# Transformer layer: layernorm, top-two routed experts, causal attention, residual sum

A Trainium2 kernel in raw Bass, and a series of changes to it. Each change is traced through the code, then its result is given.

The kernel normalises the tokens, routes each one to two of eight experts, runs the experts, and then computes attention and adds input, attention and expert rows into `out`. The attention phase walks 64 units (batch times head pair) of 20 steps; each engine runs its own Python-unrolled list of these steps, and hand-written semaphore counters order the engines. PE fills three shared PSUM banks `W0` to `W2` with small pieces such as `p0`, `xn`, `t601` or `o3`, and ACT and DVE read them back; `Pieces` numbers the pieces unit by unit for the counters `filled`, `act` and `dve`. For the later query rows, DVE transposes 32x32 blocks into `sq`, and `place` on the sync engine copies 16 strips per unit and group into `wide`, counted by `placed`. PE's `values` waits for those strips before it multiplies them with the value vectors, and `store` sends finished rows out once `dve` has counted their `o` piece.

## The inputs

The reference program's inputs, by name, type and shape:

~~~text
L0_attn_x: float32 [8, 1024, 256]
L0_attn_w_qkv: float32 [256, 16, 192]
L0_attn_w_out: float32 [16, 64, 256]
L0_ffn_wg: float32 [256, 8]
L0_ffn_w1: float32 [8, 256, 1024]
L0_ffn_b1: float32 [8, 1024]
L0_ffn_w2: float32 [8, 1024, 256]
L0_ffn_b2: float32 [8, 256]
~~~

## The kernel

This version passes the check below. Parts that the changes do not touch are left out, as marked.

~~~python
from contextlib import ExitStack
import numpy as np
import concourse.bass as bass
from concourse import mybir
F32, F32R, BF16 = mybir.dt.float32, mybir.dt.float32r, mybir.dt.bfloat16
U32 = mybir.dt.uint32
ALU, ACT, AX = mybir.AluOpType, mybir.ActivationFunctionType, mybir.AxisListType
P = 128
BATCH, SEQ, MODEL = 8, 1024, 256
TOKENS = BATCH * SEQ
TILES = TOKENS // P
MC = MODEL // P
HEADS, HDIM = 16, 64
PAIRS = HEADS // 2
QT = SEQ // P
EXPERTS, TOPK, HIDDEN = 8, 2, 1024
CAP = TOPK * TOKENS // EXPERTS
SLOTS = EXPERTS * CAP
HC = HIDDEN // P
EPS = 1e-5
QSCALE = HDIM ** -0.5
MASKED = -0.7 * 3.3895314e38
class Count:
    def __init__(self, sem, per, start=0):
        self.sem, self.per, self.start = sem, per, start
    def at(self, n, k):
        return n * self.per + (self.start + k)
def apart(eng, sem):
    eng.sem_inc(sem, 1)
def constants(nc, ctx):
    t = {}
    for name, dt in (("ident", F32), ("below", BF16), ("ones", BF16)):
        t[name] = ctx.enter_context(nc.sbuf_tensor(name, [P, P], dt))
    with ExitStack() as tmp:
        s_set, s_done = (tmp.enter_context(nc.semaphore(n)) for n in ("s_const_set", "s_const"))
# ... lines 36 to 47 left out
def layernorm_and_router(nc, k, x, wg, xn_dram, logits):
    UT = 4
    UNITS = TILES // UT
    CU = 2
    CT = CU * UT
    COLS = P // UT
    xv = x.rearrange("b s m -> (b s) m").rearrange("(u t p) m -> u p t m", t=UT, p=P)
    xnv = xn_dram.rearrange("(u t p) m -> u p t m", t=UT, p=P)
    with ExitStack() as c:
        sb = lambda n, s, d=F32: c.enter_context(nc.sbuf_tensor(n, s, d))
        ps = lambda n, s: c.enter_context(nc.psum_tensor(n, s, F32))
        sem = lambda n: c.enter_context(nc.semaphore(n))
# ... lines 60 to 83 left out
        def normalise(e, u, tiles, done):
            for t in tiles:
                at = u * UT + t
                ins = e.tensor_scalar(xn4[u][:, t, :], x4[u][:, t, :], mv[:, at, 0:1], rstd[:, at:at + 1],
                                      ALU.subtract, ALU.mult)
            ins.then_inc(done.sem, 1)
# ... lines 90 to 102 left out
        def _(e):
            e.memset(eps[:], EPS).then_inc(s_eps, 1)
            e.memset(wg_sb[:], 0.0).then_inc(s_wz, 1)
            def statistics(u):
                e.wait_ge(s_in[u], 16)
                for t in range(UT):
                    ins = e.bn_stats(stats[:, u * UT + t, :], x4[u][:, t, :])
                ins.then_inc(stat.sem, 1)
            def aggregate(u):
                e.wait_ge(stat.sem, stat.at(u, 1))
                for t in range(u * UT, (u + 1) * UT):
                    ins = e.bn_aggr(mv[:, t, :], stats[:, t, :])
                if u % CU == CU - 1:
                    ins.then_inc(aggr.sem, 1)
            def invert(n):
# ... lines 118 to 122 left out
                e.wait_ge(refine.sem, refine.at(n, 2))
                e.scalar_tensor_tensor(sq[:], mv[:, ts, 1], EPS, sq[:], ALU.add, ALU.mult).then_inc(refine.sem, 1)
                e.wait_ge(refine.sem, refine.at(n, 3))
                e.tensor_scalar(sq[:], sq[:], -0.5, 1.5, ALU.mult, ALU.add).then_inc(refine.sem, 1)
                e.wait_ge(refine.sem, refine.at(n, 4))
                e.tensor_tensor(rstd[:, ts], guess[:], sq[:], ALU.mult).then_inc(refine.sem, 1)
                e.wait_ge(refine.sem, refine.at(n, 5))
            def finish(n):
                invert(n)
                for u in range(n * CU, (n + 1) * CU):
                    normalise(e, u, range(UT - 1), norm)
# ... lines 134 to 140 left out
        def _(e):
            for u in range(UNITS):
                e.wait_ge(refine.sem, refine.at(u // CU, 5))
                normalise(e, u, range(UT - 1, UT), normp)
# ... lines 145 to 147 left out
            def root_of(n):
                e.wait_ge(aggr.sem, aggr.at(n, 1))
                e.activation(root[:, of_pair(n)], mv[:, of_pair(n), 1], ACT.Sqrt, bias=eps[:, 0:1]).then_inc(rooted.sem, 1)
            def copy(u):
                e.wait_ge(turned.sem, turned.at(u, 1))
                for h in range(2):
                    ins = e.activation(xT[u % 2][:, 4 * h:4 * h + 4, :].rearrange("p a b -> p (a b)"), pT[u % 2][:, h, :], ACT.Copy)
                ins.then_inc(copied.sem, 1)
            def take(u):
                e.wait_ge(multiplied.sem, multiplied.at(u, 1))
                e.activation(lT[u % 2][:], pL[u % 2][:], ACT.Copy).then_inc(taken.sem, 1)
            def keep(u):
                e.wait_ge(back.sem, back.at(u, 1))
                e.activation(logits[:, u * UT:(u + 1) * UT, :], pG[u % 2][:, :, 0:EXPERTS], ACT.Copy).then_inc(kept.sem, 1)
# ... lines 162 to 195 left out
            def turn(u):
                e.wait_ge(taken.sem, taken.at(u, 1))
                if u >= 2:
                    e.wait_ge(kept.sem, kept.at(u - 2, 1))
                e.transpose(pG[u % 2][:].rearrange("p t c -> p (t c)"), lT[u % 2][:], k["ident"][:]).then_inc(back.sem, 1)
# ... lines 201 to 210 left out
def route(nc, k, logits, pick, slot_token, prefetch, biases, round_first):
    E = EXPERTS
    SLOT_TILES = SLOTS // P
    with ExitStack() as c:
        sb = lambda n, s, d=F32: c.enter_context(nc.sbuf_tensor(n, s, d))
        sem = lambda n: c.enter_context(nc.semaphore(n))
# ... lines 217 to 228 left out
        GT = 2
        GROUPS, MARKS, RING = TILES // GT, GT * TOPK, 4
# ... lines 231 to 236 left out
        pD, pN = (c.enter_context(nc.psum_tensor(n, [P, TOPK, E, TILES], F32)) for n in ("pD", "pN"))
        pS = c.enter_context(nc.psum_tensor("pS", [P, SLOT_TILES], F32))
# ... lines 239 to 248 left out
        def _(e):
            prefetch(e)
        @block.gpsimd
        def _(e):
            small = {"allow_small_or_imprecise_dtypes": True}
            e.iota(ramp[:], [[0, TILES], [-1, E]], base=E, channel_multiplier=0, **small).then_inc(s_iota, 1)
            e.iota(column[:], [[0, MARKS], [1, P]], base=0, channel_multiplier=0, **small)
            e.iota(token[:], [[P, TILES]], base=0, channel_multiplier=1, **small).then_inc(s_iota, 1)
            biases(e)
        @block.vector
        def _(e):
            done = [0]
            def chain(ins):
                done[0] += 1
                ins.then_inc(s_chain, 1)
                e.wait_ge(s_chain, done[0])
# ... lines 265 to 297 left out
            chain(e.tensor_tensor(pos[:], pos[:], val[:], ALU.mult))
            chain(e.scalar_tensor_tensor(col[:], down[:], -float(CAP), pos[:], ALU.mult, ALU.add))
            row = pick[:, :, 0:TOPK].rearrange("p t j -> p j t")
            chain(e.tensor_scalar(row, col[:], float(E * CAP), None, ALU.add))
            e.tensor_tensor(pick[:, :, TOPK:].bitcast(F32).rearrange("p t j -> p j t"), top[:], val[:], ALU.mult)
            e.tensor_scalar(part[0][:], row, P - 1, None, ALU.bitwise_and)
            chain(e.tensor_scalar(part[1][:], row, P.bit_length() - 1, None, ALU.logical_shift_right))
            e.tensor_copy(slot_low[:].rearrange("p t j -> p j t"), part[0][:])
            chain(e.tensor_copy(high[:], part[1][:]))
            chain(e.scalar_tensor_tensor(high[:], high[:], 1.0, val[:], ALU.add, ALU.mult))
            chain(e.tensor_scalar(slot_high[:].rearrange("p t j -> p j t"), high[:], 1.0, None, ALU.subtract))
            def marks(i, first):
# ... lines 310 to 346 left out
        def _(e):
# ... lines 348 to 353 left out
            ins.then_inc(s_cnt, 1)
            def add(i, first, last):
                for b in range(RING):
                    g = RING * i + b
# ... lines 358 to 362 left out
                    ins.then_inc(added.sem, 1)
            add(0, True, False)
            with e.Fori(1, GROUPS // RING - 1) as i:
                add(i, False, False)
            add(GROUPS // RING - 1, False, True)
def weight_loads(nc, ctx, w1, b1, w2):
    sb = lambda n, s, d=F32: ctx.enter_context(nc.sbuf_tensor(n, s, d))
    t = {"w1r": sb("w1r", [P, MC, HIDDEN]), "w2r": sb("w2r", [P, HC, MODEL]), "b1r": sb("b1r", [EXPERTS * HC, P]),
         "w1h0": sb("w1h0", [P, MC, HIDDEN], F32R), "w2h0": sb("w2h0", [P, HC, MODEL], F32R),
         "rows": ctx.enter_context(nc.sbuf_tensor("rows", [P, 1], U32)),
         **{n: ctx.enter_context(nc.semaphore(n)) for n in ("s_wload", "s_b1", "s_whi", "s_rows")}}
    def first(e):
        e.dma_start(t["w1r"][:], w1[0].rearrange("(c p) h -> p c h", p=P)).then_inc(t["s_wload"], 16)
        e.dma_start(t["w2r"][:], w2[0].rearrange("(c p) m -> p c m", p=P)).then_inc(t["s_wload"], 16)
    def round_first(e):
        e.wait_ge(t["s_wload"], 32)
        flat = lambda x: x[:].rearrange("p a b -> p (a b)")
        for j in (1, 2):
            e.activation(flat(t[f"w{j}h0"]), flat(t[f"w{j}r"]), ACT.Copy).then_inc(t["s_whi"], 1)
    def biases(e):
        e.iota(t["rows"][:], [[0, 1]], base=0, channel_multiplier=1).then_inc(t["s_rows"], 1)
        e.wait_ge(t["s_rows"], 1)
        e.indirect_dma_start(t["b1r"][:], None, b1.rearrange("e (h p) -> (e h) p", p=P),
                             bass.IndirectOffsetOnAxis(ap=t["rows"][0:EXPERTS * HC, 0:1], axis=0)).then_inc(t["s_b1"], 16)
    return t, first, biases, round_first
class Start:
    TILES = QT + 1
    def __init__(self, nc, ctx, w_qkv, xn_dram):
        sb = lambda n, s, d=F32: ctx.enter_context(nc.sbuf_tensor(n, s, d))
        sem = lambda n: ctx.enter_context(nc.semaphore(n))
# ... lines 393 to 435 left out
def experts(nc, k, xn_dram, slot_token, raw, w1, w2, b2, y_dram, start_of_next):
    GS = 512
    GROUPS = SLOTS // GS
    PER = CAP // GS
    GT = GS // P
    with ExitStack() as c:
        sb = lambda n, s, d=F32: c.enter_context(nc.sbuf_tensor(n, s, d))
        ps = lambda n, s: c.enter_context(nc.psum_tensor(n, s, F32))
        sem = lambda n: c.enter_context(nc.semaphore(n))
# ... lines 445 to 480 left out
        NE = EXPERTS // 2
        row = lambda v, e: v[bass.ds(e, 1)]
        def loop(eng, body):
            body(0, True, False)
            with eng.Fori(1, NE - 1) as i:
                body(i, False, False)
            body(NE - 1, False, True)
# ... lines 488 to 492 left out
            def load_w(x, q):
                e.dma_start(w1r[:], row(w1v, x).rearrange("e p c h -> (e p) c h")).then_inc(wload.sem, 16)
                e.dma_start(w2r[:], row(w2v, x).rearrange("e p c h -> (e p) c h")).then_inc(wload.sem, 16)
                e.dma_start(b2c[q][:], row(b2, x).to_broadcast([P, MODEL])).then_inc(wload.sem, 16)
# ... lines 497 to 542 left out
            def split(x, q):
                e.wait_ge(wload.sem, wload.at(x, 48))
                apart(e, s_apart[0])
                for raw, hi in ((w1r, w1h[q]), (w2r, w2h[q])):
                    e.tensor_scalar(hi[:].rearrange("p a b -> p (a b)"), raw[:].rearrange("p a b -> p (a b)"), 1.0, 1.0,
                                    ALU.mult, ALU.mult).then_inc(whi.sem, 1)
# ... lines 549 to 624 left out
            def rows(sg, q, first=False):
                e.wait_ge(tX.sem, tX.at(sg, 1))
                if not first:
                    e.wait_ge(fH.sem, fH.at(sg - 2, HC))
                for m in range(MC):
                    ins = e.activation(xh[q][:, m, :], pX[m][:], ACT.Copy)
                ins.then_inc(xhi.sem, 1)
# ... lines 632 to 656 left out
        def _(e):
            def rows(sg, q):
                e.wait_ge(xhi.sem, xhi.at(sg, 1))
                for m in range(MC):
                    ins = e.tensor_tensor(xl[q][:, m, :], pX[m][:], xh[q][:, m, :].bitcast(F32), ALU.subtract)
                ins.then_inc(xlo.sem, 1)
            def split(x, q, j):
                raw, hi, lo = ((w1r, w1h[q], w1l[q]), (w2r, w2h[q], w2l[q]))[j]
                e.wait_ge(whi.sem, whi.at(x, j + 1))
                e.tensor_tensor(lo[:], raw[:], hi[:].bitcast(F32), ALU.subtract).then_inc(wlo.sem, 1)
            def down(sg, par, t, first):
# ... lines 668 to 670 left out
                if first and t == 0:
                    e.wait_ge(wload.sem, wload.at(0, 48))
                e.tensor_tensor(yb[t][:], pY[t % 2][:], b2c[par][:], ALU.add).then_inc(yv.sem, 1)
            split(0, 0, 0)
            split(0, 0, 1)
# ... lines 676 to 695 left out
def attention_and_sum(nc, k, x, xn_dram, w_qkv, w_out, pick, y_dram, out, start):
    UNITS = BATCH * PAIRS
    HALF = 512
    HT = HALF // P
    GQ = 2 * P
    GROUPS = SEQ // GQ
    AHEAD = Start.TILES
    VW = 4 * HDIM
    BL = 32
    QUARTERS = P // BL
    ROUNDS = [(3, 2), (4, 1), (5, 0), (6,), (7,)]
    SUB, RING = 4, 3
    STEPS = SUB * len(ROUNDS)
    ORDER = [(i, h) for rows in ROUNDS for i in rows for h in range(2)]
    SCALE_ORDER = [(i, h) for rows in ROUNDS for i in (rows if 0 not in rows else rows[::-1]) for h in range(2)]
    PLACE = {row: j for j, row in enumerate(ORDER)}
    FIRST = [sum(2 * len(rows) for rows in ROUNDS[:r]) for r in range(len(ROUNDS) + 1)]
    ROUND_OF = {i: r for r, rows in enumerate(ROUNDS) for i in rows}
    OFFSET = {3: 0, 2: HALF, 4: 0, 1: HALF + 2 * P, 5: 0, 0: HALF + 2 * P, 6: 0, 7: 0}
# ... lines 715 to 718 left out
    SQUARED = [4, 5, 6, 7]
    in_squares = lambda n, i: i in SQUARED and n < UNITS - 1
    TURNS = {"t30": [(3, 0, 0, 4)], "t31": [(3, 1, 0, 4)], "t20": [(2, 0, 0, 3)], "t21": [(2, 1, 0, 3)],
             "t1": [(1, 0, 0, 2), (1, 1, 0, 2)], "t0": [(0, 0, 0, 1), (0, 1, 0, 1)]}
    TURNS |= {f"t{i}{h}{c}": [(i, h, c * HT, min(HT, i + 1 - c * HT))] for i in SQUARED for c in range(-(-(i + 1) // HT)) for h in range(2)}
    STEP_OF = {"v0": 0, "xn": 1,
# ... lines 725 to 728 left out
    ACT_STEP = {"v0": 2, "xn": 2, "t30": 4, "t31": 4, "t20": 8, "t21": 8, "v1": 10, "p1": 12,
                "p0": 12, "t1": 13, "t0": 16, "p2": 17, "p3": 18}
    DVE_STEP = {"xn": 3, "o0": 6, "o1": 10, "p1": 12, "o2": 12, "p0": 15, "p2": 19, "p3": 19, "o3": STEPS + 2}
    BANK_OF = {"v0": 0, "xn": 1,
               "t30": 2, "t31": 0, "o0": 1,
               "t20": 2, "t21": 0, "o1": 1, "v1": 2, "p1": 0, "o2": 1,
               "p0": 2, "t1": 0,
               "t0": 2, "p2": 0, "p3": 1, "o3": 2}
    END_STEP = {4: (UNITS - 1, 12), 5: (UNITS - 1, 16), 6: (UNITS, 0), 7: (UNITS, 4)}
    DVE_STEP |= {f"t6{h}{c}": 2 for h in range(2) for c in range(2)}
    END_TURNS = {at: [t for t in TURNS if int(t[1]) == i and len(t) == 4] for i, at in END_STEP.items()}
    BANK_OF |= {t: j % 3 for turns in END_TURNS.values() for j, t in enumerate(turns)}
    BEFORE = ["p0", "p1", "p2", "p3", "v0", "v1"]
    by_act = lambda name: name[0] in "pvx" or (name[0] == "t" and not (len(name) == 4 and name[2] == "1"))
    by_dve = lambda name: name[0] in "pox" or not by_act(name)
    RUN_STEP = [(1, 3), (1, 7), (1, 15)]
    RUN_GROUPS = [(0, 1), (2,), (3,)]
    RUN_OF = {g: j for j, groups in enumerate(RUN_GROUPS) for g in groups}
    RUNS = len(RUN_GROUPS)
    def run_at(n, s):
        for j, (later, step) in enumerate(RUN_STEP):
            if s == step and 0 <= n - later < UNITS:
                return n - later, j
        return None
    POOL_AT = {"split_w": 1, "total": 5, "choose": 6, "fetch0": 8, "fetch1": 9, "weigh": 13, "add": 14, "split_wv": 17}
    turns_of = lambda i: [t for t in TURNS if i in [at[0] for at in TURNS[t]]]
    turn_unit = lambda n, t: n if t in STEP_OF else END_STEP[TURNS[t][0][0]][0]
    def pieces(n):
        if n < 0:
            return [(0, p) for p in BEFORE]
        there = {p: n + 1 < UNITS for p in ("p0", "p1", "p2", "p3", "v0", "v1")} | {"xn": n + AHEAD < TILES}
        own = [(s, p) for p, s in STEP_OF.items() if there.get(p, n > 0 if p[0] == "o" else n < UNITS)]
        own += [(s, t) for (m, s), turns in END_TURNS.items() if m == n for t in turns]
        return sorted(own, key=lambda at: at[0])
    class Pieces:
        def __init__(self, sem_, own):
            self.sem, self.value, at = sem_, {}, 0
            for n in range(-1, UNITS + 1):
                for _, p in pieces(n):
                    at += own(p)
                    self.value[n, p] = at
        def at(self, n, name):
            return self.value[n, name]
    with ExitStack() as c:
        sb = lambda n, s, d=F32: c.enter_context(nc.sbuf_tensor(n, s, d))
        ps = lambda n, s: c.enter_context(nc.psum_tensor(n, s, F32))
        sem = lambda n: c.enter_context(nc.semaphore(n))
# ... lines 776 to 779 left out
        pT = [sb(f"pT{g}", [P, 2, 2 * g + 2, GQ]) for g in range(GROUPS)]
        sq = {g: sb(f"squares{g}", [P, QUARTERS, 4, 2 * g + 2, BL]) for g in (2, 3)}
        wide = {g: pT[g][:].rearrange("p h k q -> p (h k q)").rearrange("p (a x r) -> p a x r", x=4, a=QUARTERS) for g in (2, 3)}
        pr = start.pr + [sb(f"pr{i}", [P, SEQ]) for i in range(len(start.pr), 2 * RING)]
        negm, rsum, rinv = (sb(n, [P, 4 * RING]) for n in ("negm", "rsum", "rinv"))
# ... lines 785 to 793 left out
        S = two(lambda i: ps(f"S{i}", [P, SEQ]))
        O = ps("O", [P, 2 * GQ])
        banks = [ps(f"W{i}", [P, HALF])[:] for i in range(3)]
        work_bank = lambda name: banks[BANK_OF.get(name, 0)]
        flat = lambda t: t.rearrange("p a b -> p (a b)")
        room_of = lambda n, i, h: pr[2 * room(n, i) + h]
# ... lines 800 to 807 left out
        with ExitStack() as pre:
            psem = lambda n: pre.enter_context(nc.semaphore(n))
            s_tr, s_hi, s_lo = (psem(n) for n in ("s_ptr", "s_phi", "s_plo"))
            CT = start.per
# ... lines 812 to 815 left out
            def _(e):
                e.dma_start(wo_raw, wov).then_inc(s_wo, 16)
# ... lines 818 to 827 left out
            def _(e):
                for t in range(AHEAD):
                    e.wait_ge(s_tr, t + 1)
                    e.activation(flat(xnh[:, t]), bank[t % 4][:, 0:MODEL], ACT.Copy).then_inc(s_hi, 1)
            @block.vector
            def _(e):
                for t in range(AHEAD):
                    e.wait_ge(s_hi, t + 1)
                    e.tensor_tensor(flat(xnl[:, t]), bank[t % 4][:, 0:MODEL], flat(xnh[:, t]).bitcast(F32),
                                    ALU.subtract).then_inc(s_lo, 1)
            @block.gpsimd
            def _(e):
                for g in (2, 3):
                    e.memset(sq[g][:, :, 0::2, 2 * g + 1, :], 0.0)
        score, negmax, expd, scaled = (Count(sem(f"s_{n}"), len(ORDER)) for n in ("score", "negmax", "expd", "scaled"))
        recip = Count(sem("s_recip"), len(ROUNDS))
        squared = Count(sem("s_squared"), 2 * len(SQUARED))
        placed = {g: Count(sem(f"s_placed{g}"), 16 * QUARTERS * QUARTERS) for g in (2, 3)}
        pv = Count(sem("s_pv"), RUNS)
        ohi, olo = Count(sem("s_ohi"), RUNS), Count(sem("s_olo"), RUNS)
        filled = Pieces(sem("s_filled"), lambda name: True)
        act = Pieces(sem("s_act"), by_act)
        dve = Pieces(sem("s_dve"), by_dve)
        wload, wvload = Count(sem("s_wload_a"), 32), Count(sem("s_wvload"), 32)
        wscaled = Count(sem("s_wscaled"), 1)
        whi, wlo = (Count(sem(f"s_{n}_a"), MC) for n in ("whi", "wlo"))
        wvhi, wvlo = Count(sem("s_wvhi"), MC), Count(sem("s_wvlo"), MC)
# ... lines 855 to 857 left out
        ygot = Count(sem("s_ygot"), 32)
        sum1, sum2 = (Count(sem(f"s_sum{i}"), 1) for i in range(2))
        summed = Count(sem("s_summed"), 1)
        block = c.enter_context(nc.Block())
        back = lambda n, s, d: (n, s - d) if s >= d else (n - 1, s - d + STEPS)
        ALL = [(n, s) for n in range(UNITS) for s in range(STEPS)]
        END = [(UNITS, s) for s in range(STEPS)]
        names_at = lambda n, s: [p for at, p in pieces(n) if at == s] if n >= 0 else []
        def read_at(n, s, step):
            return [(m, p) for m in (n - 1, n) if 0 <= m <= UNITS for at, p in pieces(m) if step.get(p, at + 1) == s + (n - m) * STEPS]
        def strip(g, a, b):
            to, of = slice(b * BL, (b + 1) * BL), slice(a * BL, (a + 1) * BL)
            return wide[g][to, a].rearrange("p x r -> p (x r)"), sq[g][of, b].rearrange("p x k i -> p (x k i)")
        @block.sync
        def _(e):
            def load_w(m):
                for c_ in range(MC):
                    e.dma_start(wr[:, 2 * c_:2 * c_ + 2], wv[m % PAIRS][:, c_, :, 0:2 * HDIM]).then_inc(wload.sem, 16)
            def load_wv(m):
                for c_ in range(MC):
                    e.dma_start(wvr[:, c_], wvv[m % (PAIRS // 2)][:, c_, :, 2 * HDIM:]).then_inc(wvload.sem, 16)
            def place(n, g):
                e.wait_ge(squared.sem, squared.at(n, 4 * g - 4))
                if n > 0:
                    e.wait_ge(pv.sem, pv.at(n - 1, RUN_OF[g] + 1))
                for a in range(QUARTERS):
                    for b in range(QUARTERS):
                        e.dma_start(*strip(g, a, b)).then_inc(placed[g].sem, 16)
            def store(b, g):
                e.wait_ge(dve.sem, dve.at((b + 1) * PAIRS, f"o{g}"))
                e.dma_start(outv[:, b, 2 * g:2 * g + 2], res[:, 2 * g:2 * g + 2]).then_inc(stored[g].sem, 16)
            def refill(b, g):
                if b > 0:
                    e.wait_ge(stored[g].sem, stored[g].at(b - 1, 16))
                e.dma_start(res[:, 2 * g:2 * g + 2], xv[:, b, 2 * g:2 * g + 2]).then_inc(rload[g].sem, 16)
# ... lines 893 to 927 left out
        def _(e):
            def project(n, name):
# ... lines 930 to 935 left out
                for m in range(MC):
                    for ws, xs in ((wh, xnh), (wh, xnl), (wl, xnh)):
                        ins = e.matmul(W, ws[:, 2 * m + of_k], xs[:, t0:t0 + HT, m, :],
                                       start=(i == 0), stop=(i == 3 * MC - 1))
                        i += 1
                return ins
            def values_of(n, name):
                W, pair = work_bank(name), (n + 1) // 2
# ... lines 944 to 947 left out
                for t in range(2):
                    terms = [(xs, ws, m) for m in range(MC) for xs, ws in ((xnh, wvh), (xnh, wvl), (xnl, wvh))]
                    for j, (xs, ws, m) in enumerate(terms):
                        ins = e.matmul(W[:, t * VW:(t + 1) * VW], xs[:, t0 + t, m, :], ws[:, m, :],
                                       start=(j == 0), stop=(j == len(terms) - 1))
                return ins
            def turn_xn(n):
                W = work_bank("xn")
                e.wait_ge(xload.sem, xload.at(n, 16))
                for m in range(MC):
                    ins = e.transpose(W[:, m * P:(m + 1) * P], xnt[:, m * P:(m + 1) * P], k["ident"][:])
                return ins
            def out_project(n, name):
                W, g, of = work_bank(name), int(name[1]), n - 1
                if of == 0 and g == 0:
                    e.wait_ge(s_wolo, 1)
                e.wait_ge(olo.sem, olo.at(of, RUN_OF[g] + 1))
                for t in range(2):
                    ts_ = slice(g % 2 * GQ + t * P, g % 2 * GQ + (t + 1) * P)
                    for i, (os_, ws) in enumerate(((oh, woh), (oh, wol), (ol, woh))):
                        ins = e.matmul(W[:, t * MODEL:(t + 1) * MODEL], os_[:, ts_], ws[:, of % PAIRS, :],
                                       start=(i == 0), stop=(i == 2))
                return ins
            def turn_p(n, name):
                W, unit, at = work_bank(name), min(n, UNITS - 1), 0
                i, h, _, _ = TURNS[name][-1]
                e.wait_ge(scaled.sem, scaled.at(unit, SCALE_ORDER.index((i, h)) + 1))
                for i, h, k0, blocks in TURNS[name]:
                    for b in range(blocks):
                        cols = slice(OFFSET[i] + (k0 + b) * P, OFFSET[i] + (k0 + b + 1) * P)
                        ins = e.transpose(W[:, at * P:(at + 1) * P], room_of(unit, i, h)[:, cols], k["ident"][:])
                        at += 1
                return ins
            def work(n, name):
                same = [(m, p) for m in (n - 1, n) if m >= -1 for _, p in pieces(m) if BANK_OF.get(p, 0) == BANK_OF[name]]
                same = same[:same.index((n, name))]
                if same:
                    m, p = same[-1]
                    if by_act(p):
                        e.wait_ge(act.sem, act.at(m, p))
                    if by_dve(p):
                        e.wait_ge(dve.sem, dve.at(m, p))
                if name[0] == "p":
                    ins = project(n, name)
                elif name[0] == "v":
                    ins = values_of(n, name)
                elif name == "xn":
                    ins = turn_xn(n)
                elif name[0] == "t":
                    ins = turn_p(n, name)
                else:
                    ins = out_project(n, name)
                ins.then_inc(filled.sem, 1)
            def scores(n, r):
# ... lines 1002 to 1010 left out
                for i in ROUNDS[r]:
                    off, w = OFFSET[i], multiplied_width.get(i, width(i))
                    for f in range(-(-w // HALF)):
                        cols = min(HALF, w - f * HALF)
# ... lines 1015 to 1017 left out
                                ins = e.matmul(S[h][:, off + f * HALF:off + f * HALF + cols], t[hs, i * P:(i + 1) * P],
                                               u[f][n % 2][hs, 0:cols], start=(j == 0), stop=(j == len(terms) - 1))
                                if (f + 1) * HALF >= w and j == len(terms) - 1:
                                    ins.then_inc(score.sem, 1)
            def values(n, j):
                groups = RUN_GROUPS[j]
                if in_squares(n, 2 * groups[0]):
                    g = groups[0]
                    e.wait_ge(placed[g].sem, placed[g].at(n + 1, 0))
                else:
                    for m, name in [(turn_unit(n, t), t) for g in groups for i in (2 * g, 2 * g + 1) for t in turns_of(i)]:
                        if by_act(name):
                            e.wait_ge(act.sem, act.at(m, name))
                        else:
                            e.wait_ge(dve.sem, dve.at(m, name))
                if j == 0:
                    e.wait_ge(act.sem, act.at(n // 2 * 2 - 1, "v1"))
                    if n > 0:
                        e.wait_ge(olo.sem, olo.at(n - 1, RUNS))
                else:
                    e.wait_ge(act.sem, act.at(n // 2 * 2, "v1"))
                    e.wait_ge(olo.sem, olo.at(n, j))
                for g in groups:
                    KT, o0 = 2 * g + 2, g % 2 * GQ
                    for kt in range(KT):
                        a = P if kt == KT - 1 else 0
                        for h in range(2):
                            hs = slice(h * HDIM, (h + 1) * HDIM)
                            vs = slice(n % 2 * P + h * HDIM, n % 2 * P + (h + 1) * HDIM)
                            turned_p = wide_of(g, h, kt, a // P) if in_squares(n, 2 * g) else pT[g][:, h, kt, a:GQ]
                            ins = e.matmul(O[hs, o0 + a:o0 + GQ], vv[n // 2 % 2][:, kt, vs], turned_p,
                                           start=(kt == 0), stop=(kt == KT - 1))
                ins.then_inc(pv.sem, 1)
            for _, name in pieces(-1):
                work(-1, name)
            for n, s in ALL + END:
                if n < UNITS and s % SUB == 0:
                    scores(n, s // SUB)
                for name in names_at(n, s):
                    work(n, name)
                if run_at(n, s):
                    values(*run_at(n, s))
        def keep(e, n, name):
            at = 0
            for i, h, k0, blocks in TURNS[name]:
# ... lines 1063 to 1065 left out
                at += blocks
            return ins
        @block.scalar
        def _(e):
            def softmax(n, j):
                i, h = ORDER[j]
                c0, p = column(n, i, h), room_of(n, i, h)[:, OFFSET[i]:OFFSET[i] + width(i)]
                e.wait_ge(negmax.sem, negmax.at(n, j + 1))
                e.activation(p, p, ACT.Exp, bias=negm[:, c0:c0 + 1], scale=-1.0, accum_out=rsum[:, c0:c0 + 1]).then_inc(expd.sem, 1)
            def work(n, name):
                W = work_bank(name)
                e.wait_ge(filled.sem, filled.at(n, name))
                if name == "xn":
                    ins = e.activation(xnh[:, (n + AHEAD) % (2 * QT)].rearrange("p m c -> p (m c)"), W[:, 0:MODEL], ACT.Copy)
                elif name[0] == "v":
                    i, pair = int(name[1]) + 2 * ((n + 1) % 2), (n + 1) // 2
                    if pair >= 2:
                        e.wait_ge(pv.sem, pv.at(2 * pair - 3, RUNS))
                    ins = e.activation(flat(vv[pair % 2][:, 2 * i:2 * i + 2, :]), W, ACT.Copy)
                elif name[0] == "t":
                    unit, g = min(n, UNITS - 1), TURNS[name][0][0] // 2
                    if unit > 0:
                        e.wait_ge(pv.sem, pv.at(unit - 1, RUN_OF[g] + 1))
                    ins = keep(e, n, name)
                else:
                    f, of_k = int(name[1]) // 2, int(name[1]) % 2
                    unit = n + 1
                    ins = e.activation(kh[f][unit % 2][:] if of_k else qh[:, f * HALF:(f + 1) * HALF], W, ACT.Copy)
                ins.then_inc(act.sem, 1)
            def run(n, j):
                e.wait_ge(pv.sem, pv.at(n, j + 1))
                if j == 0 and n > 0:
                    e.wait_ge(filled.sem, filled.at(n, "o3"))
# ... lines 1099 to 1101 left out
                e.activation(oh[:, cols], O[:, cols], ACT.Copy).then_inc(ohi.sem, 1)
            for _, name in pieces(-1):
                work(-1, name)
            for n, s in ALL + END:
                if run_at(*back(n, s, 1)):
                    run(*run_at(*back(n, s, 1)))
                for m, name in read_at(n, s, ACT_STEP):
                    if by_act(name):
                        work(m, name)
                r, x = s // SUB, s % SUB
                if n < UNITS and FIRST[r] + x < FIRST[r + 1]:
                    softmax(n, FIRST[r] + x)
        @block.vector
        def _(e):
            def row_min(n, j):
                i, h = ORDER[j]
                r, off, w, c0 = ROUND_OF[i], OFFSET[i], width(i), column(n, i, h)
                if i == ROUNDS[r][0]:
                    m, q = (n, r - RING) if r >= RING else (n - 1, r - RING + len(ROUNDS))
                    if m >= 0:
                        for of in ROUNDS[q]:
                            if in_squares(m, of):
                                e.wait_ge(squared.sem, squared.at(m, 2 * SQUARED.index(of) + h + 1))
                            else:
                                for t in turns_of(of):
# ... lines 1127 to 1129 left out
                e.tensor_tensor_reduce(room_of(n, i, h)[:, off:off + w], S[h][:, off:off + w], late[:, SEQ - w:], 1.0, -MASKED,
                                       ALU.add, ALU.min, negm[:, c0:c0 + 1]).then_inc(negmax.sem, 1)
            def reciprocals(n, r):
                c0, c1 = column(n, ROUNDS[r][0], 0), column(n, ROUNDS[r][-1], 1) + 1
                e.wait_ge(expd.sem, expd.at(n, FIRST[r + 1]))
                e.reciprocal(rinv[:, c0:c1], rsum[:, c0:c1]).then_inc(recip.sem, 1)
            def work(n, name):
                W = work_bank(name)
                if by_act(name):
                    e.wait_ge(act.sem, act.at(n, name))
                else:
                    e.wait_ge(filled.sem, filled.at(n, name))
                if name == "xn":
                    slot = (n + AHEAD) % (2 * QT)
                    ins = e.tensor_tensor(xnl[:, slot].rearrange("p m c -> p (m c)"), W[:, 0:MODEL],
                                          xnh[:, slot].rearrange("p m c -> p (m c)").bitcast(F32), ALU.subtract)
                elif name[0] == "o":
                    g, of = int(name[1]), n - 1
                    if of % PAIRS == 0:
                        e.wait_ge(rload[g].sem, rload[g].at(of // PAIRS, 16))
                    if of % QT // 2 == g:
                        e.wait_ge(summed.sem, summed.at(of, 1))
                    r = flat(res[:, 2 * g:2 * g + 2, :])
                    ins = e.tensor_tensor(r, W, r, ALU.add)
                elif name[0] == "t":
                    e.wait_ge(pv.sem, pv.at(UNITS - 2, RUN_OF[TURNS[name][0][0] // 2] + 1))
                    ins = keep(e, n, name)
                else:
                    f, of_k = int(name[1]) // 2, int(name[1]) % 2
                    unit, cols = n + 1, slice(f * HALF, (f + 1) * HALF)
                    hi, lo = (kh[f][unit % 2][:], kl[f][unit % 2][:]) if of_k else (qh[:, cols], ql[:, cols])
                    ins = e.tensor_tensor(lo, W, hi.bitcast(F32), ALU.subtract)
                ins.then_inc(dve.sem, 1)
            def square(n, i, h):
                g, KT = i // 2, i + 1
                if n > 0 and i % 2 == 0 and h == 0:
                    e.wait_ge(placed[g].sem, placed[g].at(n, 0))
                e.wait_ge(scaled.sem, scaled.at(n, SCALE_ORDER.index((i, h)) + 1))
                e.transpose(sq[g][:, :, 2 * h + i % 2, 0:KT, :],
                            room_of(n, i, h)[:, OFFSET[i]:OFFSET[i] + KT * P].rearrange("p (k b i) -> p b k i", b=QUARTERS, i=BL)
                            ).then_inc(squared.sem, 1)
            def run(n, j):
                cols = slice(0, 2 * GQ) if j == 0 else slice((j - 1) * GQ, j * GQ)
                e.wait_ge(ohi.sem, ohi.at(n, j + 1))
                e.tensor_tensor(ol[:, cols], O[:, cols], oh[:, cols].bitcast(F32), ALU.subtract).then_inc(olo.sem, 1)
            for _, name in pieces(-1):
                if by_dve(name):
                    work(-1, name)
            for n, s in ALL + END + [(UNITS + 1, s) for s in range(SUB)]:
                r, x = s // SUB, s % SUB
                m, q = back(n, s, SUB)[0], (r - 1) % len(ROUNDS)
                if x == 0 and 0 <= m < UNITS:
                    reciprocals(m, q)
                if run_at(*back(n, s, 1)):
                    run(*run_at(*back(n, s, 1)))
                for of, name in read_at(n, s, DVE_STEP):
                    if by_dve(name):
                        work(of, name)
# ... lines 1188 to 1197 left out
        def _(e):
            def scale(n, j):
                i, h = SCALE_ORDER[j]
                c0, p = column(n, i, h), room_of(n, i, h)[:, OFFSET[i]:OFFSET[i] + width(i)]
                e.wait_ge(recip.sem, recip.at(n, ROUND_OF[i] + 1))
                e.tensor_scalar(p, p, rinv[:, c0:c0 + 1], 1.0, ALU.mult, ALU.mult).then_inc(scaled.sem, 1)
            def split_w(m):
                e.wait_ge(wload.sem, wload.at(m, 32))
                e.tensor_scalar(raw_q, raw_q, -QSCALE, 1.0, ALU.mult, ALU.mult).then_inc(wscaled.sem, 1)
                e.wait_ge(wscaled.sem, wscaled.at(m, 1))
                e.wait_ge(filled.sem, filled.at(m - 1, "p3"))
                for c_ in range(MC):
                    e.tensor_scalar(wh_[c_], wr_[c_], 1.0, 1.0, ALU.mult, ALU.mult).then_inc(whi.sem, 1)
                e.wait_ge(whi.sem, whi.at(m, MC))
                for c_ in range(MC):
                    e.tensor_tensor(wl_[c_], wr_[c_], wh_[c_].bitcast(F32), ALU.subtract).then_inc(wlo.sem, 1)
            def split_wv(m):
                e.wait_ge(wvload.sem, wvload.at(m, 32))
                e.wait_ge(filled.sem, filled.at(2 * m, "v1"))
                for c_ in range(MC):
                    e.tensor_scalar(wvh[:, c_], flat(wvr[:, c_]), 1.0, 1.0, ALU.mult, ALU.mult).then_inc(wvhi.sem, 1)
                e.wait_ge(wvhi.sem, wvhi.at(m, MC))
                for c_ in range(MC):
                    e.tensor_tensor(wvl[:, c_], flat(wvr[:, c_]), wvh[:, c_].bitcast(F32), ALU.subtract).then_inc(wvlo.sem, 1)
            def choose(m):
                if m > 0:
                    e.wait_ge(summed.sem, summed.at(m - 1, 1))
                e.tensor_copy(sel[:], pick[:, m, :]).then_inc(picked.sem, 1)
            def fetch(m, j):
                e.wait_ge(picked.sem, picked.at(m, 1))
                if m == 0 and j == 0:
                    for s_ in start.s_yst:
                        e.wait_ge(s_, 16 * (SLOTS // P // len(start.s_yst)))
                e.indirect_dma_start(yg[j][:], None, y_dram,
                                     bass.IndirectOffsetOnAxis(ap=sel[:, j:j + 1], axis=0)).then_inc(ygot.sem, 16)
            def weigh(m):
                e.wait_ge(ygot.sem, ygot.at(m, 32))
                for j in range(TOPK):
                    ins = e.tensor_scalar(yg[j][:], yg[j][:], sel[:, 2 + j:3 + j].bitcast(F32), 1.0, ALU.mult, ALU.mult)
                ins.then_inc(sum1.sem, 1)
            def add(m):
                e.wait_ge(sum1.sem, sum1.at(m, 1))
                e.tensor_tensor(yg[0][:], yg[0][:], yg[1][:], ALU.add).then_inc(sum2.sem, 1)
            def total(m):
                e.wait_ge(sum2.sem, sum2.at(m, 1))
                g = m % QT // 2
                if m % QT == 0:
                    e.wait_ge(rload[g].sem, rload[g].at(m // QT, 16))
                else:
                    e.wait_ge(dve.sem, dve.at(m, f"o{g}"))
                r = res[:, m % QT, :]
                e.tensor_tensor(r, r, yg[0][:], ALU.add).then_inc(summed.sem, 1)
            e.wait_ge(s_wo, 16)
            e.tensor_scalar(woh[:], wo_raw, 1.0, 1.0, ALU.mult, ALU.mult).then_inc(s_wohi, 1)
            for n, s in ALL + END:
                r, x = s // SUB, s % SUB
                m, q = back(n, s, SUB)[0], (r - 1) % len(ROUNDS)
                if x == 0 and 0 <= m < UNITS:
                    for j in range(FIRST[q], FIRST[q + 1]):
                        scale(m, j)
                for name, at in POOL_AT.items():
                    if s != at:
                        continue
                    if name == "total" and n > 0:
                        total(n - 1)
                    if n == UNITS:
                        continue
                    if name == "choose":
                        choose(n)
                    elif name == "split_w" and n + 1 < UNITS:
                        split_w(n)
                    elif name == "split_wv" and n % 2 == 0 and n // 2 + 1 < UNITS // 2:
                        split_wv(n // 2)
                    elif name[:5] == "fetch":
                        fetch(n, int(name[5]))
                    elif name == "weigh":
                        weigh(n)
                    elif name == "add":
                        add(n)
def program(nc, x, w_qkv, w_out, wg, w1, b1, w2, b2, out):
    xn_dram = nc.dram_tensor("xn", (TOKENS, MODEL), F32).ap()
    y_dram = nc.dram_tensor("y", (SLOTS, MODEL), F32).ap()
    with ExitStack() as c:
        k = constants(nc, c)
        pick = c.enter_context(nc.sbuf_tensor("pick", [P, TILES, 4], U32))
        start = Start(nc, c, w_qkv, xn_dram)
        with ExitStack() as c1:
            slot_token = c1.enter_context(nc.sbuf_tensor("slot_token", [P, SLOTS // P], U32))
            raw, first_weights, biases, round_first = weight_loads(nc, c1, w1, b1, w2)
            with ExitStack() as c2:
                logits = c2.enter_context(nc.sbuf_tensor("logits", [P, TILES, EXPERTS], F32))
# ... lines 1289 to 1292 left out
_INS = ["L0_attn_x", "L0_attn_w_qkv", "L0_attn_w_out", "L0_ffn_wg", "L0_ffn_w1", "L0_ffn_b1", "L0_ffn_w2", "L0_ffn_b2"]
def kernel(**inputs):
# ... lines 1295 to 1298 left out
    for name in _INS:
        a = np.ascontiguousarray(inputs[name])
        arrays[f"in_{name}"] = a
        args.append(nc.dram_tensor(f"in_{name}", a.shape, mybir.dt.from_np(a.dtype), kind="ExternalInput").ap())
    out = nc.dram_tensor("out", (BATCH, SEQ, MODEL), F32, kind="ExternalOutput").ap()
    program(nc, *args, out)
    r = run_bass_kernel_spmd(nc, [arrays], core_ids=[0])
    return r.results[0]["out"]
~~~

## The check

Each version is built for the chip and then run in the instruction-level simulator with its race detector on. The run must end, and the outputs must be finite and agree with the reference within bounds. A version can fail by a data race (a PSUM bank conflict among them), a semaphore race, a deadlock, NaN or inf, wrong values, a read of memory that it has not written, or a refusal by the build. The simulator fills memory that was never written with NaN and refuses most reads of bytes that still belong to an earlier tile.

## Change 1, to the kernel above

~~~diff
--- before.py
+++ after.py
@@ -864,7 +864,7 @@
         END = [(UNITS, s) for s in range(STEPS)]
         names_at = lambda n, s: [p for at, p in pieces(n) if at == s] if n >= 0 else []
         def read_at(n, s, step):
-            return [(m, p) for m in (n - 1, n) if 0 <= m <= UNITS for at, p in pieces(m) if step.get(p, at + 1) == s + (n - m) * STEPS]
+            return [(m, p) for m in (n - 1, n) if m >= 0 for at, p in pieces(m) if step.get(p, at + 1) == s + (n - m) * STEPS]
         def strip(g, a, b):
             to, of = slice(b * BL, (b + 1) * BL), slice(a * BL, (a + 1) * BL)
             return wide[g][to, a].rearrange("p x r -> p (x r)"), sq[g][of, b].rearrange("p x k i -> p (x k i)")
~~~

The change replaces the condition `0 <= m <= UNITS` in `read_at` by `m >= 0`, so `pieces(UNITS + 1)` is also examined in the vector engine's extra steps. Two things are to be checked: whether no piece of unit `UNITS + 1` matches one of those steps under `DVE_STEP`, and whether `read_at` still returns `o3` of unit `UNITS` there exactly once.

`UNITS` is 64, `STEPS` is 20, and only the vector loop calls `read_at` with `n` = 65, for `s` = 0 to 3. Every other call has `n` at most 64, where the old upper bound held anyway. In `pieces(65)` the `p` and `v` names fail `n + 1 < UNITS`, `xn` fails 65 + 9 < 64, the `t` names fail `n < UNITS`, and `END_STEP` names only units 63 and 64. The `o` names do pass, through `n > 0`. Their entries in `DVE_STEP` are 6, 10, 12 and 22, while for `m` = `n` = 65 the right side is `s` + 0, which is 0 to 3. No piece of unit 65 is returned, so `work` never looks up a number that `Pieces` did not assign.

For `m` = 64 the right side is `s` + 20, which is 20 to 23. `o3` has step 22 and matches at `s` = 2 only; `o0` to `o2` are below 20, the `t6` pieces have step 2, and the `t7` pieces take 4 + 1. Within unit 64 itself `s` ends at 19, below 22. `o3` of unit 64 is returned exactly once.

Verdict: it passes the check.

Result: the version passed the check.

## Change 2, on top of change 1

~~~diff
--- before.py
+++ after.py
@@ -735,7 +735,6 @@
                "p0": 2, "t1": 0,
                "t0": 2, "p2": 0, "p3": 1, "o3": 2}
     END_STEP = {4: (UNITS - 1, 12), 5: (UNITS - 1, 16), 6: (UNITS, 0), 7: (UNITS, 4)}
-    DVE_STEP |= {f"t6{h}{c}": 2 for h in range(2) for c in range(2)}
     END_TURNS = {at: [t for t in TURNS if int(t[1]) == i and len(t) == 4] for i, at in END_STEP.items()}
     BANK_OF |= {t: j % 3 for turns in END_TURNS.values() for j, t in enumerate(turns)}
     BEFORE = ["p0", "p1", "p2", "p3", "v0", "v1"]
@@ -1175,7 +1174,7 @@
             for _, name in pieces(-1):
                 if by_dve(name):
                     work(-1, name)
-            for n, s in ALL + END + [(UNITS + 1, s) for s in range(SUB)]:
+            for n, s in ALL + END:
                 r, x = s // SUB, s % SUB
                 m, q = back(n, s, SUB)[0], (r - 1) % len(ROUNDS)
                 if x == 0 and 0 <= m < UNITS:
~~~

The change removes the `t6` entries from `DVE_STEP`, so those pieces take the default step, and drops the vector loop's extra steps after `END`. Two things are to be checked: whether every piece that `dve` counts, `o3` of unit `UNITS` included, is still performed, and whether the vector engine performs its pieces in the order in which `Pieces` numbers them for `dve`.

`o3` has `DVE_STEP` 22, so `read_at` returns unit 64's `o3` only at step 2 of unit 65. `ALL + END` stops at step 19 of unit 64, so that piece is never performed and the last `store` could not pass. That fault waits at the very end; the numbering breaks earlier.

`Pieces` numbers unit 63 before unit 64: for `dve`, `o3` of unit 63 is 567, `t610` is 568, `t611` is 569. Without their entries `t610` and `t611` take step 0 + 1 of unit 64, while `o3` of unit 63 stays at 22, step 2 of unit 64. DVE runs `t610` first, and its increment makes `dve` 567.

PE's `t601` uses `W2` (index 2 in its turn list), as `o3` does, and waits for `dve.at(63, "o3")`. It passes early, overwrites `W2`, and ACT copies it. DVE finishes `t611`, in `W0`, and then reads `W2` for `o3`. Nothing orders this read with ACT's copy of `t601`. The PSUM page of the Trainium skill calls two engines reading one bank and quadrant a collision, and the projection is already lost.

Verdict: it fails with a data race.

Result: the version failed with a data race.

~~~text
PsumBankConflict: PSUM bank conflict (core 0): DVE READ(W2) and the earlier Activation READ(W2) both use PSUM bank 7, partitions 0-31, and nothing orders them: the earlier instruction is Activation instruction #2903 and engine DVE is only synchronized with Activation instructions through #2902. Two engines may not access one 2048-byte PSUM bank within the same 32-partition quadrant at the same time, reads included and whether or not their bytes overlap (here partitions 0-127 on Activation and 0-127 on DVE): the bank is one single-ported RAM per partition and the hardware does not arbitrate. On trn2 the NEFF runs to completion and NRT reports TRAINIUM_NC_ERROR_TYPE_PSUM_COLLISION (NRT_EXEC_COMPLETED_WITH_ERR, code 1004), a colliding read can return corrupted data and a colliding Activation or DVE write is mostly dropped; measured for every pairing of a PE write, an Activation read or write and a DVE read or write in one block, clean across quadrants and across banks. Order the two with a semaphore wait, or put them on different banks. (neuron-cc's scheduler fences such pairs, in a pass concourse does not run; Tile serializes the accesses to each PSUM bank.)
[cut]
~~~

## Change 3, on top of change 1

~~~diff
--- before.py
+++ after.py
@@ -1175,7 +1175,7 @@
             for _, name in pieces(-1):
                 if by_dve(name):
                     work(-1, name)
-            for n, s in ALL + END + [(UNITS + 1, s) for s in range(SUB)]:
+            for n, s in ALL + END:
                 r, x = s // SUB, s % SUB
                 m, q = back(n, s, SUB)[0], (r - 1) % len(ROUNDS)
                 if x == 0 and 0 <= m < UNITS:
~~~

The change ends the vector engine's loop at `ALL + END`, dropping the `SUB` steps of unit `UNITS + 1` that followed. Two things are to be checked: whether `o3` of unit `UNITS` is still performed within the remaining steps so that the last `store` can pass its wait on `dve`, and whether the dropped steps held no call of `reciprocals`, `run` or `square` that is needed.

`o3` has `DVE_STEP` `STEPS + 2` = 22. For unit 64, `read_at` compares 22 with `s + (n - m) * STEPS`, which is met only at `n` = 65, `s` = 2. The loop now ends at unit 64, step 19, where the right side for `m` = 64 is 19, so this piece is not performed. The pieces counted by `dve` are 256 `p`, 55 `xn`, 256 `o` and 8 `t`, together 575; DVE leaves its loop having posted 574.

The dropped steps held nothing else that matters. `back(65, 0, SUB)` gives unit 64, which fails `m < UNITS`, so no `reciprocals`; `run_at` saw steps 19, 0, 1 and 2, none in `RUN_STEP`. The squares end with unit 62, and `values(62, 2)` needs them placed by step 15 of unit 63.

The run stops at `store(7, 3)`. SP waits for `dve.at(64, "o3")` = 575. The increment `ins.then_inc(dve.sem, 1)` belongs to DVE's `work`, and DVE has no piece left. SP can neither issue the store nor finish the block, so the run cannot end.

Verdict: it deadlocks.

Result: the version deadlocked.

~~~text
DeadlockException: Deadlock detected!
simulate(): machine quiescent with 5 timeline(s) still parked — deadlock:
  The program has branches, so an instruction said to be still to come may never run.
  Core 0: SP is stuck at I-12337 (DMACopy, kernel.py:888): s_dve (Sem198) is 574 and must be >= 575. Everything found on this core that adds to it has run; DVE I-40523 (TensorTensor, kernel.py:1153) is the last in program order.
  Core 0: ACT is stuck at I-44523 (EventSemaphore, just after kernel.py:1102): barrier_Pool_Activation_PE_DVE_SP_release (Sem97) is 0 and must be >= 1. PL I-44532 (EventSemaphore) would add 4, but comes 1 instruction after I-44531, where PL is stuck.
[cut]
~~~
